# A change to a kernel

A Trainium2 kernel in raw Bass. Each change is traced through the code before it is run; then its result is given, and at the end why.

## The inputs

The reference program's inputs, by name, type and shape:

~~~text
L0_attn_hidden_states: float32 [1, 1024, 512]
L0_attn_wq: float32 [512, 512]
L0_attn_bq: float32 [512]
L0_attn_wk: float32 [512, 512]
L0_attn_bk: float32 [512]
L0_attn_wv: float32 [512, 512]
L0_attn_bv: float32 [512]
L0_attn_wl: float32 [512, 512]
L0_attn_bl: float32 [512]
L0_ffn_gate: float32 [8, 16]
L0_ffn_kernel: float32 [512, 512]
L0_ffn_bias: float32 [512]
L0_ffn_lora_A: float32 [16, 32, 512]
L0_ffn_lora_B: float32 [16, 512, 32]
L0_ffn_lora_A_shared: float32 [32, 512]
L0_ffn_lora_B_shared: float32 [512, 32]
L0_c: float32 [1, 512]
L0_wmod: float32 [512, 3072]
~~~

## The kernel

This version passes the check below. Parts that the changes do not touch are left out, as marked.

~~~python
from contextlib import ExitStack
from concourse import mybir
F32 = mybir.dt.float32
F32R = mybir.dt.float32r
ALU = mybir.AluOpType
ACT = mybir.ActivationFunctionType
AX_X = mybir.AxisListType.X
AX_XY = mybir.AxisListType.XY
P = 128
BANKS = 8
BANK = 512
EPS = 1e-5
GATE_FLOOR = 0.25
WARM = 32
def out_parts(NB, hid):
    parts = [(j, slice(0, hid)) for j in range(NB - 1)]
    return parts + [(NB - 1, slice(0, hid // 2)), (NB - 1, slice(hid // 2, hid))]
def bank_plan(NB, IC, NSH, NCT):
    def half(k, n):
        return range(k * n, (k + 1) * n)
    uses = [("h_t", i, "a") for i in half(0, IC)]
    uses += [("mod_attn", i, "v") for i in range(2)]
    uses += [("wk_t", i, "v") for i in range(IC)]
    uses += [("k", i, "a") for i in half(0, IC)]
    uses += [("wq_t", i, "v") for i in range(IC)]
    uses += [("h_t", i, "a") for i in half(1, IC)]
    uses += [("q", i, "a") for i in half(0, IC)]
    uses += [("mod_ffn", 0, "v"), ("gate_attn", 0, "v"), ("gate_ffn", 0, "v")]
    uses += [("k", i, "a") for i in half(1, IC)]
    uses += [("wv_t", i, "v") for i in range(IC)]
    uses += [("scores", s, "a") for s in half(0, NSH)]
    uses += [("q", i, "a") for i in half(1, IC)]
    uses += [("v", i, "a") for i in half(0, IC)]
    uses += [("scores", s, "a") for s in half(1, NSH)]
    uses += [("v", i, "a") for i in half(1, IC)]
    uses += [("ctx", s, "v") for s in half(0, NSH)]
    uses += [("b_t", i, "a") for i in range(IC)]
    uses += [("as_t", 0, "a"), ("bs_t", 0, "v")]
    uses += [("ctx_t", i, "v") for i in half(0, NCT)]
    uses += [("b_eff", 0, "v"), ("b_eff", 1, "v")]
    uses += [("ctx", s, "v") for s in half(1, NSH)]
    uses += [("h2_t", 0, "a")]
    uses += [("a_eff", 0, "a"), ("ctx_t", NCT, "v"), ("ctx_t", NCT + 1, "v")]
    uses += [("a_eff", 1, "a"), ("ctx_t", NCT + 2, "v"), ("ctx_t", NCT + 3, "v")]
    uses += [("h2_t", 1, "a")]
    uses += [("a_eff", i, "a") for i in range(2, IC)]
    for j in range(NB):
        if 0 < j < NB - 1:
            uses += [("h2_t", j + 1, "a")]
        uses += [("ax", j, "v"), ("out", j, "v")]
    uses += [("out", NB, "v")]
    return uses
def adaln_block(nc, x, wq, bq, wk, bk, wv, bv, gate, kern, bias, lora_a, lora_b, lora_as, lora_bs, cond, wmod, out):
    tokens, hid = x.shape[1], x.shape[2]
    lora_n, rank = lora_a.shape[0], lora_a.shape[1]
    D = 16
    H = hid // D
    NB = tokens // P
    IC = hid // P
    HALF = 2
    SLOT = 4
    NBH = NB // HALF
    SIDE = 2
    STACK = 2
    QUAD = SIDE * STACK
    HT = tokens // HALF
    NG2 = HT // (SLOT * QUAD)
    GP = SIDE * NG2
    GB = BANK // (SLOT * H)
    NSH = NG2 // GB
    NCH = NSH // 2
    CH = 2 * BANK
    RCH = CH // H
    NCT = D // 4
    SCALE = float(D) ** -0.5
    W = IC * hid
    NH = IC * HT
    XN_ACT = range(1, NBH)
    XN_DVE = NB - len(XN_ACT)
    QCOLS = SLOT * H * GP // 4
    assert NB == 8 and IC == 4 and H == 32 and gate.shape[0] == NB and lora_n * rank == hid and rank == 32
    NG = P // rank
    uses = bank_plan(NB, IC, NSH, NCT)
    parts = out_parts(NB, hid)
    use_no = {(s, i): u for u, (s, i, _) in enumerate(uses)}
    with ExitStack() as ctx:
        def sb(name, cols, dt=F32):
            return ctx.enter_context(nc.sbuf_tensor(name, [P, cols], dt))
        def sem(name):
            return ctx.enter_context(nc.semaphore(name))
        KB = 1024
        area = -(-nc.sbuf_base // 32) * 32
        sb("area", 192 * KB // 4)
        def at(name, kb, cols, dt=F32):
            return nc.alloc_sbuf_tensor_at(name, [P, cols], dt, offset=area + kb * KB)[:]
        wm_attn_r = at("wm_attn", 0, 2 * W)
# ... lines 97 to 115 left out
        wk_hi, wk_lo = at("wk_hi", 112, W, F32R), at("wk_lo", 120, W, F32R)
# ... lines 117 to 137 left out
        ones = sb("ones", P)
# ... lines 139 to 144 left out
        silu = sb("silu", 4 * IC)
# ... lines 146 to 151 left out
        rstd = sb("rstd", NB)
# ... lines 153 to 156 left out
        ps = ctx.enter_context(nc.psum_tensor("ps", [P, BANKS * BANK], F32))
        def chunked(reg):
            return reg.rearrange("p (c n) -> p c n", c=IC)
        xn = [t.rearrange("p (j n) -> p j n", j=NBH) for t in x_r]
        xr = [t.rearrange("p (j n) -> p j n", j=NBH) for t in xres_r]
        xr_ds = [t.rearrange("p (s h d) -> p d s h", s=SLOT, d=D) for t in xres_r]
        xn2 = xn2_r.rearrange("p (j n) -> p j n", j=NBH)
        wm_attn = chunked(wm_attn_r)
        wk_nat, wq_nat, wv_nat = chunked(wk_nat_r), chunked(wq_nat_r), chunked(wv_nat_r)
        sign_tmp = wm_next[0][:, 0:hid]
        k_st, q_st, v_st = [stage_k0, stage_k1], [stage_q0, stage_q1], [stage_v0, stage_v1]
        k_n = [t.rearrange("p (n c) -> p c n", c=IC) for t in k_st]
        q_n = [t.rearrange("p (n c g) -> p c n g", n=SLOT * STACK, c=IC) for t in q_st]
        k_sa = [t.rearrange("p (s a n) -> p s a n", s=SLOT, a=STACK) for t in k_st]
        q_sa = [t.rearrange("p (s a n) -> p s a n", s=SLOT, a=STACK) for t in q_st]
# ... lines 172 to 196 left out
        psum_written = sem("psum_written")
        dve_emptied = sem("dve_emptied")
        act_emptied = sem("act_emptied")
        dve_chain = sem("dve_chain")
        pool_chain = sem("pool_chain")
        cond_in = sem("cond_in")
        wm_attn_in = [sem(f"wm_attn_in{c}") for c in range(IC)]
        wm_rest_in = [sem(f"wm_rest_in{c}") for c in range(IC)]
        wm_begun = sem("wm_begun")
        wm_used = sem("wm_used")
        x_in = [sem(f"x_in{j}") for j in range(NB)]
        wk_in = [sem(f"wk_in{c}") for c in range(IC)]
        wq_in = sem("wq_in")
# ... lines 210 to 223 left out
        ident_made = sem("ident_made")
        diag_zero = sem("diag_zero")
        q2_zero = sem("q2_zero")
        w_hi_made = sem("w_hi_made")
# ... lines 228 to 247 left out
        xn_ready = sem("xn_ready")
        shift_ready = sem("shift_ready")
        xn_by_act = sem("xn_by_act")
# ... lines 251 to 262 left out
        ones_made = sem("ones_made")
        eps_made = sem("eps_made")
        def row(s, a):
            return (s % 2 * SLOT + s // 2 * STACK + a) * D
        def bank(stage, i):
            b = use_no[stage, i] % BANKS
            return ps[:, b * BANK:(b + 1) * BANK]
        def written(stage, i):
            return use_no[stage, i] + 1
        def emptied(stage, i):
            u = use_no[stage, i]
            who = uses[u][2]
            return (dve_emptied if who == "v" else act_emptied), sum(1 for w in uses[:u + 1] if w[2] == who)
        block = ctx.enter_context(nc.Block())
        @block.sync
        def _(sp):
            sp.dma_start(silu[:, 0:IC], cond[0].rearrange("(c p) -> p c", p=P),
                         allow_slow_non_contiguous=True).then_inc(cond_in, 16)
            wm = wmod.rearrange("(c p) n -> p c n", p=P)
            x_rows = x[0].rearrange("(j p) n -> p j n", p=P)
            def load_x(j):
                sp.dma_start(xn[j // NBH][:, j % NBH, :], x_rows[:, j, :]).then_inc(x_in[j], 16)
            for j in range(NBH):
                load_x(j)
            for c in range(IC):
                sp.dma_start(wm_attn[:, c, :], wm[:, c, 0:2 * hid]).then_inc(wm_attn_in[c], 16)
            for c in range(IC):
                sp.dma_start(wk_nat[:, c, :],
                             wk.rearrange("(h c d) n -> c d h n", c=IC, d=D)[c]).then_inc(wk_in[c], 16)
            for c in range(IC):
                sp.dma_start(wq_nat[:, c, :],
                             wq.rearrange("(h c d) n -> c d h n", c=IC, d=D)[c]).then_inc(wq_in, 16)
            for j in range(NBH, NB):
                load_x(j)
            def load_wm(chunks):
                for c in chunks:
                    sp.dma_start(([wm_sum] + wm_next)[c], wm[:, c, 2 * hid:6 * hid]).then_inc(wm_rest_in[c], 16)
            load_wm((0, 1))
            for n, bias_row in enumerate((bk, bq)):
                for c in range(IC):
                    sp.dma_start(b_col[:, n * IC + c:n * IC + c + 1],
                                 bias_row.rearrange("(h c d) -> c d h", c=IC, d=D)[c],
                                 allow_slow_non_contiguous=True).then_inc(b_col_in, 16)
            sp.dma_start(b_col[:, 2 * IC:3 * IC], bv.rearrange("(p c) -> p c", c=IC),
                         allow_slow_non_contiguous=True).then_inc(b_col_in, 16)
            sp.dma_start(gate_all, gate.rearrange("b n -> (b n)").partition_broadcast(P)).then_inc(gate_in, 16)
            load_wm((2, 3))
            sp.dma_start(wv_nat, wv.rearrange("(p c) n -> p c n", c=IC)).then_inc(wv_in, 16)
            sp.dma_start(bs_nat, lora_bs.rearrange("(c p) r -> p c r", p=P)).then_inc(lsh_in, 16)
            def to_diagonal(rows, dst, done):
                for s in range(SLOT):
                    for a in range(STACK):
                        sp.dma_start(dst(s, a), rows[:, s, a, :]).then_inc(done, 16)
            def k_to_diagonal(k):
                sp.wait_ge(diag_zero, SLOT * (k + 1))
                sp.wait_ge(*emptied("k", (k + 1) * IC - 1))
                to_diagonal(k_sa[k], lambda s, a: diag_s[k][row(s, a):row(s, a) + D, s, :], k_diag_in[k])
            def q_to_diagonal(k):
                sp.wait_ge(q2_zero, 2 * STACK)
                sp.wait_ge(*emptied("q", (k + 1) * IC - 1))
                to_diagonal(q_sa[k], lambda s, a: q2_a[row(s, a):row(s, a) + D, a, :], q_diag_in[k])
            def v_to_diagonal(k):
                sp.wait_ge(psum_written, written("scores", (k + 1) * NSH - 1))
                sp.wait_ge(*emptied("v", (k + 1) * IC - 1))
                for b in range(SIDE):
                    for a in range(STACK):
                        q = b * STACK + a
                        t = a * SIDE + b
                        sp.dma_start(diag_s[k][H * q:H * (q + 1), t, :], v_q[k][:, t, :]).then_inc(v_diag_in[k], 16)
# ... lines 332 to 352 left out
            def tail_rows(src):
                return src[0:rank, :].bitcast(F32).unsqueeze(1).to_broadcast([rank, NB, hid])
# ... lines 355 to 373 left out
        def _(pool):
# ... lines 375 to 380 left out
            def take_lo(k):
                for i in range(IC):
                    c = slice(i * BANK, (i + 1) * BANK)
                    pool.wait_ge(h_hi_made, k * IC + i + 1)
                    nc.gpsimd.tensor_tensor(hT_lo[k][:, c], h_full[:, c], hT_hi[k][:, c].bitcast(F32),
                                            ALU.subtract).then_inc(h_split, 1)
            def clear(k, quarters):
                for s in quarters:
                    nc.gpsimd.memset(diag_s[k][:, s, :], 0.0).then_inc(diag_zero, 1)
# ... lines 390 to 405 left out
            def shift_rows(c):
                pool.wait_ge(max_ready, c + 1)
                rows = s_rows[c // NCH][:, c % NCH]
                nc.gpsimd.tensor_tensor(rows, rows,
                                        rmax[:, c % 2 * RCH:(c % 2 + 1) * RCH].unsqueeze(2).to_broadcast([P, RCH, H]),
                                        ALU.subtract).then_inc(shifted, 1)
            def normalise_rows(c):
                pool.wait_ge(inv_ready, c + 1)
                rows = s_rows[c // NCH][:, c % NCH]
                nc.gpsimd.tensor_tensor(rows, rows,
                                        rinv[:, c % 2 * RCH:(c % 2 + 1) * RCH].unsqueeze(2).to_broadcast([P, RCH, H]),
                                        ALU.mult).then_inc(normed, 1)
            def gate_ctx(s, n):
                pool.wait_ge(*emptied("ctx", s + n - 1))
                part = ctx_q[:, :, s % NSH * GB:(s % NSH + n) * GB, :]
                nc.gpsimd.tensor_tensor(part, part,
                                        ga_col[:].unsqueeze(1).unsqueeze(1).to_broadcast([P, QUAD, n * GB, D]),
                                        ALU.mult).then_inc(ctx_gated, 1)
# ... lines 424 to 442 left out
            for j in range(NB):
                pool.wait_ge(xn_ready, XN_DVE + j + 1)
                x_j = xr[j // NBH][:, j % NBH, :]
                nc.gpsimd.tensor_tensor(x_j, x_j, bias_bc[:], ALU.add).then_inc(biased, 1)
        @block.scalar
        def _(act):
            def empty(stage, i, dst, src=None):
                act.wait_ge(psum_written, written(stage, i))
                nc.scalar.activation(dst, bank(stage, i) if src is None else src, ACT.Copy).then_inc(act_emptied, 1)
            def clear_q2(n):
                nc.scalar.activation(q2_r[:, n * CH:(n + 1) * CH], ones[:, 0:1].to_broadcast([P, CH]), ACT.Copy,
                                     scale=0.0).then_inc(q2_zero, 1)
            act.wait_ge(ones_made, 1)
            clear_q2(0)
            act.wait_ge(cond_in, 16)
            nc.scalar.activation(silu[:, IC:2 * IC], silu[:, 0:IC], ACT.Exp, scale=-1.0).then_inc(exp_c, 1)
            def take_hi(stage, i, hi):
                act.wait_ge(psum_written, written(stage, i))
                nc.scalar.activation(hi[:, i * BANK:(i + 1) * BANK], bank(stage, i), ACT.Copy).then_inc(w_hi_made, 1)
            def deviations(k, j0, j1):
                act.wait_ge(var_ready, k + 1)
                nc.scalar.activation(std[:, j0:j1], mv[:].rearrange("p (j s) -> p j s", s=2)[:, j0:j1, 1],
                                     ACT.Sqrt, bias=eps[:, 0:1]).then_inc(std_ready, 1)
            def h_t(i):
                act.wait_ge(psum_written, written("h_t", i))
                nc.scalar.activation(h_full[:, i % IC * BANK:(i % IC + 1) * BANK], bank("h_t", i), ACT.Identity,
                                     bias=modc[:, i % IC:i % IC + 1],
                                     scale=modc[:, IC + i % IC:IC + i % IC + 1]).then_inc(act_emptied, 1)
            def h_high_part(i):
                act.wait_ge(*emptied("h_t", i))
                c = slice(i % IC * BANK, (i % IC + 1) * BANK)
                nc.scalar.activation(hT_hi[i // IC][:, c], h_full[:, c], ACT.Copy).then_inc(h_hi_made, 1)
            def project(stage, i, dst, n):
                act.wait_ge(psum_written, written(stage, i))
                c = i % IC
                src = bank(stage, i)
                if stage == "q":
                    src = src.rearrange("p (n g) -> p n g", g=GP)
                nc.scalar.activation(dst[i // IC][:, c], src, ACT.Identity,
                                     bias=b_col[:, n * IC + c:n * IC + c + 1]).then_inc(act_emptied, 1)
            def project_v(i):
                act.wait_ge(psum_written, written("v", i))
                c = i % IC
                nc.scalar.activation(v_n[i // IC][:, c],
                                     bank("v", i).rearrange("p (s q g) -> p s q g", s=SLOT, q=QUAD), ACT.Identity,
                                     bias=b_col[:, 2 * IC + c:2 * IC + c + 1]).then_inc(act_emptied, 1)
# ... lines 489 to 491 left out
                clear_q2(n)
            deviations(0, 0, NBH)
            act.wait_ge(shift_ready, 1)
            for n, j in enumerate(XN_ACT):
                nc.scalar.activation(xn[0][:, j, :], xn[0][:, j, :], ACT.Identity, bias=shift[:, n:n + 1],
                                     scale=rstd[:, j:j + 1]).then_inc(xn_by_act, 1)
            act.wait_ge(*emptied("mod_attn", 0))
            h_t(0)
            h_high_part(0)
            h_t(1)
            act.wait_ge(*emptied("mod_attn", 1))
            for i in range(2, IC):
                h_t(i)
            for i in range(1, IC):
                h_high_part(i)
            clear_q2(2 * STACK - 1)
            deviations(1, NBH, NB)
            act.wait_ge(wm_rest_in[0], 16)
            nc.scalar.activation(wm_sum, wm_sum, ACT.Copy, scale=silu[:, 2 * IC:2 * IC + 1]).then_inc(wm_begun, 1)
            act.wait_ge(b_col_in, 16 * (2 * IC + 1))
            project("k", 0, k_n, 0)
# ... lines 513 to 531 left out
            def scores(c):
                for s in (2 * c, 2 * c + 1):
                    n = s % NSH
                    empty("scores", s, sreg[c // NCH][:, n * BANK:(n + 1) * BANK])
            def exp_chunk(c):
                act.wait_ge(shifted, c + 1)
                rows = s_rows[c // NCH][:, c % NCH]
                nc.scalar.activation(rows, rows, ACT.Exp, scale=SCALE).then_inc(exped, 1)
# ... lines 540 to 551 left out
            def ctx_low_part(s):
                act.wait_ge(psum_written, written("ctx", s))
                n = s % NSH
                nc.scalar.activation(ctx_w[:, :, n * GB * D:(n + 1) * GB * D],
                                     bank("ctx", s).rearrange("p (u q n) -> p u q n", u=2, q=QUAD)[:, 0],
                                     ACT.Copy, scale=half_mask[:, 0:1]).then_inc(ctx_low, 1)
            for c in range(NCH, 2 * NCH):
                scores(c)
# ... lines 560 to 592 left out
            def h2_t(j):
                act.wait_ge(psum_written, written("h2_t", j))
                if j >= NBH:
                    act.wait_ge(psum_written, written("ax", j - NBH))
                    act.wait_ge(h2_split, j - NBH + 1)
                for c in range(IC):
                    ins = nc.scalar.activation(h2F[:, j % NBH, c, :], bank("h2_t", j)[:, c * P:(c + 1) * P],
                                               ACT.Identity, bias=modc[:, 2 * IC + c:2 * IC + c + 1],
                                               scale=modc[:, 3 * IC + c:3 * IC + c + 1])
                    if j == 0 and c < IC - 1:
                        ins.then_inc(h2_begun, 1)
                ins.then_inc(act_emptied, 1)
            def h2_high_part(j):
                act.wait_ge(*emptied("h2_t", j))
                if j >= NBH:
                    act.wait_ge(psum_written, written("out", j - NBH))
                c = slice(j % NBH * hid, (j % NBH + 1) * hid)
                nc.scalar.activation(h2_hi[:, c], h2_full[:, c], ACT.Copy).then_inc(h2_hi_made, 1)
            act.wait_ge(*emptied("mod_ffn", 0))
            def take_a(i):
                act.wait_ge(psum_written, written("a_eff", i))
                src = bank("a_eff", i)[:, 0:NB * rank].rearrange("p (q r l) -> p q l r", q=2, l=NG)
                for u in range(2):
                    ins = nc.scalar.activation(a_cat[i].rearrange("p (q l) u r -> p q l u r", q=2)[:, :, :, u],
                                               src, ACT.Copy)
                ins.then_inc(act_emptied, 1)
# ... lines 619 to 625 left out
            for j in range(NB):
# ... lines 627 to 631 left out
                nc.scalar.activation(ax_parts[:, j % 2 * P:(j % 2 + 1) * P], bank("ax", j)[:, 0:P],
                                     ACT.Copy).then_inc(ax_hi_made, 1)
                if j < 2:
                    deviations(j + 4, 2 * j + 4, 2 * j + 6)
# ... lines 636 to 638 left out
        def _(dve):
            chain = [0]
            def link(ins):
                chain[0] += 1
                ins.then_inc(dve_chain, 1)
                dve.wait_ge(dve_chain, chain[0])
            mv_v = mv[:].rearrange("p (j s) -> p j s", s=2)
            dve.wait_ge(ident_made, 1)
            nc.vector.tensor_reduce(quarter_mask[:], ident[:].rearrange("p (n r) -> p n r", r=rank), AX_X, ALU.add)
            nc.vector.tensor_reduce(half_mask[:], ident[:].rearrange("p (y u h) -> p u y h", u=2, h=H), AX_XY, ALU.add)
            nc.vector.tensor_reduce(rank_mask[:], ident[:].rearrange("p (n r) -> p r n", r=rank), AX_X,
                                    ALU.add).then_inc(masks_made, 1)
            dve.wait_ge(exp_c, 1)
            link(nc.vector.tensor_scalar(silu[:, 2 * IC:3 * IC], silu[:, IC:2 * IC], 1.0, None, ALU.add))
            link(nc.vector.reciprocal(silu[:, 3 * IC:4 * IC], silu[:, 2 * IC:3 * IC]))
            link(nc.vector.tensor_tensor(silu[:, 2 * IC:3 * IC], silu[:, 0:IC], silu[:, 3 * IC:4 * IC], ALU.mult))
            def layer_norm_stats(j0, j1, x_v, arrived=None):
                for j in range(j0, j1):
                    if arrived:
                        dve.wait_ge(arrived[j], 16)
                    ins = nc.vector.bn_stats(stats[:, 6 * j:6 * j + 6], x_v[j // NBH][:, j % NBH, :])
                link(ins)
                for j in range(j0, j1):
                    ins = nc.vector.bn_aggr(mv_v[:, j, :], stats[:, 6 * j:6 * j + 6])
                ins.then_inc(var_ready, 1)
            def normalise(k, j0, j1, dst, x_v):
                dve.wait_ge(std_ready, k + 1)
                link(nc.vector.reciprocal(rstd[:, j0:j1], std[:, j0:j1]))
                for j in range(j0, j1):
                    nc.vector.scalar_tensor_tensor(out=dst(j), in0=x_v[j // NBH][:, j % NBH, :], scalar=mv_v[:, j, 0:1],
                                                   in1=rstd[:, j:j + 1].to_broadcast([P, hid]),
                                                   op0=ALU.subtract, op1=ALU.mult).then_inc(xn_ready, 1)
            weights_taken = [0]
            def take_wk(o):
                dve.wait_ge(psum_written, written("wk_t", o))
                src = bank("wk_t", o).rearrange("p (i n) -> p i n", i=IC)
                hi, lo = (t.rearrange("p (i o n) -> p o i n", i=IC, o=IC)[:, o] for t in (wk_hi, wk_lo))
                nc.vector.tensor_copy(hi, src).then_inc(w_hi_made, 1)
                weights_taken[0] += 1
                dve.wait_ge(w_hi_made, weights_taken[0])
                nc.vector.tensor_tensor(lo, src, hi.bitcast(F32), ALU.subtract).then_inc(dve_emptied, 1)
            def take_lo(stage, i, hi, lo):
                weights_taken[0] += 1
                dve.wait_ge(w_hi_made, weights_taken[0])
                c = slice(i * BANK, (i + 1) * BANK)
                nc.vector.tensor_tensor(lo[:, c], bank(stage, i), hi[:, c].bitcast(F32),
                                        ALU.subtract).then_inc(dve_emptied, 1)
            layer_norm_stats(0, NBH, xn, x_in)
            dve.wait_ge(std_ready, 1)
            link(nc.vector.reciprocal(rstd[:, 0:NBH], std[:, 0:NBH]))
            a = slice(XN_ACT[0], XN_ACT[-1] + 1)
            nc.vector.scalar_tensor_tensor(out=shift[:], in0=mv_v[:, a, 0], scalar=-1.0, in1=rstd[:, a],
                                           op0=ALU.mult, op1=ALU.mult).then_inc(shift_ready, 1)
            dve.wait_ge(wm_attn_in[0], 16)
            link(nc.vector.tensor_scalar(wm_attn[:, 0], wm_attn[:, 0], silu[:, 2 * IC:2 * IC + 1], None, ALU.mult))
            nc.vector.tensor_scalar(xn[0][:, 0, :], xn[0][:, 0, :], mv_v[:, 0, 0:1], rstd[:, 0:1],
                                    ALU.subtract, ALU.mult).then_inc(xn_ready, 1)
            for c in range(1, IC):
                dve.wait_ge(wm_attn_in[c], 16)
                for i in range(1 if c + 1 < IC else 2):
                    total, chunk = wm_attn[:, 0], wm_attn[:, c]
                    if c + 1 == IC:
                        total, chunk = (t.rearrange("p (u i n) -> p u i n", u=2, i=2)[:, :, i] for t in (total, chunk))
                    ins = nc.vector.scalar_tensor_tensor(out=total, in0=chunk,
                                                         scalar=silu[:, 2 * IC + c:2 * IC + c + 1], in1=total,
                                                         op0=ALU.mult, op1=ALU.add)
                    if c + 1 < IC:
                        link(ins)
                    else:
                        ins.then_inc(mod_summed, 1)
            for i in range(2):
                dve.wait_ge(psum_written, written("mod_attn", i))
                nc.vector.tensor_copy(modc[:, 2 * i:2 * i + 2], bank("mod_attn", i)[:, 0:2])
                nc.vector.tensor_scalar(modc[:, IC + 2 * i:IC + 2 * i + 2], bank("mod_attn", i)[:, 2:4], 1.0, None,
                                        ALU.add).then_inc(dve_emptied, 1)
            for o in range(IC):
                take_wk(o)
            layer_norm_stats(NBH, NB, xn, x_in)
            normalise(1, NBH, NB, lambda j: xn[1][:, j - NBH, :], xn)
            dve.wait_ge(gate_in, 16)
            gate_l = gate_all.rearrange("p (m l) -> p m l", l=NG)
            link(nc.vector.tensor_tensor(gate_l, gate_l, quarter_mask[:].unsqueeze(1).to_broadcast([P, NB * IC, NG]),
                                         ALU.mult))
            nc.vector.tensor_reduce(gate_col[:].rearrange("p (c b) -> p b c", c=IC),
                                    gate_all.rearrange("p (b c l) -> p b c l", c=IC, l=NG), AX_X,
                                    ALU.add).then_inc(gate_picked, 1)
            def add_modulation(c):
                dve.wait_ge(wm_rest_in[c], 16)
                nc.vector.scalar_tensor_tensor(out=wm_sum, in0=wm_next[c - 1], scalar=silu[:, 2 * IC + c:2 * IC + c + 1],
                                               in1=wm_sum, op0=ALU.mult, op1=ALU.add).then_inc(wm_used, 1)
                dve.wait_ge(wm_used, c)
            dve.wait_ge(wm_begun, 1)
# ... lines 731 to 737 left out
            nc.vector.tensor_scalar(modc[:, 3 * IC:4 * IC], bank("mod_ffn", 0)[:, IC:2 * IC], 1.0, None,
                                    ALU.add).then_inc(dve_emptied, 1)
            dve.wait_ge(masks_made, 1)
            for name, dst in (("gate_attn", ga_bc), ("gate_ffn", gb_bc)):
                dve.wait_ge(psum_written, written(name, 0))
                link(nc.vector.tensor_scalar(sign_tmp, bank(name, 0), 0.0, 2.0, ALU.is_ge, ALU.mult))
                nc.vector.scalar_tensor_tensor(out=dst[:], in0=sign_tmp, scalar=-1.0, in1=bank(name, 0),
                                               op0=ALU.add, op1=ALU.mult).then_inc(dve_emptied, 1)
                dve.wait_ge(*emptied(name, 0))
                link(nc.vector.tensor_scalar(dst[:], dst[:], GATE_FLOOR, None, ALU.max))
                ins = nc.vector.scalar_tensor_tensor(out=dst[:], in0=sign_tmp, scalar=-1.0, in1=dst[:],
# ... lines 749 to 762 left out
            def row_max(c):
                b = c % 2
                dve.wait_ge(*emptied("scores", 2 * c + 1))
                nc.vector.tensor_reduce(rmax[:, b * RCH:(b + 1) * RCH], s_rows[c // NCH][:, c % NCH], AX_X,
                                        ALU.max).then_inc(max_ready, 1)
            def row_sum(c):
                b = c % 2
                dve.wait_ge(exped, c + 1)
                link(nc.vector.tensor_reduce(rsum[:, b * RCH:(b + 1) * RCH], s_rows[c // NCH][:, c % NCH], AX_X,
                                             ALU.add))
                if c >= 2:
                    dve.wait_ge(normed, c - 1)
                nc.vector.reciprocal(rinv[:, b * RCH:(b + 1) * RCH], rsum[:, b * RCH:(b + 1) * RCH]).then_inc(inv_ready, 1)
            def turn(c):
                dve.wait_ge(normed, c + 1)
                if c % NCH:
                    dve.wait_ge(turned, c)
                k, n = c // NCH, c % NCH
                nc.vector.transpose(p_t[k][:, n * CH:(n + 1) * CH], sreg[k][:, n * CH:(n + 1) * CH]).then_inc(turned, 1)
            def ctx_high_part(s):
                dve.wait_ge(ctx_low, s + 1)
                n = s % NSH
                dst = ctx_w[:, :, n * GB * D:(n + 1) * GB * D]
                nc.vector.scalar_tensor_tensor(
                    out=dst, in0=bank("ctx", s).rearrange("p (u q n) -> p u q n", u=2, q=QUAD)[:, 1],
                    scalar=half_mask[:, 1:2], in1=dst, op0=ALU.mult, op1=ALU.add).then_inc(dve_emptied, 1)
# ... lines 789 to 807 left out
            def add_x(k, banks):
                dve.wait_ge(x_again[k], 16)
                for i in banks:
                    dve.wait_ge(psum_written, written("ctx_t", k * NCT + i))
                    dst = xr_ds[k][:, 4 * i:4 * i + 4]
                    nc.vector.tensor_tensor(dst, bank("ctx_t", k * NCT + i).rearrange("p (d s h) -> p d s h", d=4, h=H),
                                            dst, ALU.add).then_inc(dve_emptied, 1)
            def split_h2(j):
                c = slice(j % NBH * hid, (j % NBH + 1) * hid)
                dve.wait_ge(h2_hi_made, j + 1)
                nc.vector.tensor_tensor(h2_lo[:, c], h2_full[:, c], h2_hi[:, c].bitcast(F32),
                                        ALU.subtract).then_inc(h2_split, 1)
            def to_xn2(j):
                return xn2[:, j % NBH, :]
# ... lines 822 to 841 left out
            for j in range(NB):
                dve.wait_ge(ax_hi_made, j + 1)
                hi, lo = (slice((2 * n + j % 2) * P, (2 * n + j % 2 + 1) * P) for n in range(2))
                nc.vector.tensor_tensor(ax_parts[:, lo], bank("ax", j)[:, 0:P], ax_parts[:, hi].bitcast(F32),
                                        ALU.subtract).then_inc(dve_emptied, 1)
                if j == 1:
                    layer_norm_stats(6, 8, xr)
# ... lines 849 to 854 left out
                for n, (_, cols) in enumerate(parts):
                    if parts[n][0] == j:
# ... lines 857 to 859 left out
                        nc.vector.tensor_tensor(part, bank("out", n)[:, 0:cols.stop - cols.start], gb_bc[:, cols],
                                                ALU.mult).then_inc(out_gated, 1)
                        dve.wait_ge(out_gated, n + 1)
                        nc.vector.tensor_tensor(dst, part, dst, ALU.add).then_inc(dve_emptied, 1)
        @block.tensor
        def _(pe):
            def take(stage, i):
                u = use_no[stage, i]
                if u >= BANKS:
                    pe.wait_ge(*emptied(*uses[u - BANKS][0:2]))
                return bank(stage, i)
            def gate_rows(stage, o0):
                nc.tensor.matmul(take(stage, 0), ones[:], wm_sum[:, o0:o0 + hid],
                                 start=True, stop=True).then_inc(psum_written, 1)
            def transposes(stage, i, blocks):
                dst = take(stage, i)
                for n, src in enumerate(blocks):
                    k, m = src.shape[0], src.shape[1]
                    ins = nc.tensor.transpose(dst[0:m, n * k:(n + 1) * k], src, ident[0:k, 0:k])
                ins.then_inc(psum_written, 1)
            def weight_t(stage, w_nat, chunks):
                for i in chunks:
                    transposes(stage, i, [w_nat[:, c, i * P:(i + 1) * P] for c in range(IC)])
            def split_product(dst, a_hi, a_lo, b_hi, b_lo, start, stop):
                nc.tensor.matmul(dst, a_hi, b_lo, start=start, stop=False)
                nc.tensor.matmul(dst, a_lo, b_hi, start=False, stop=False)
                return nc.tensor.matmul(dst, a_hi, b_hi, start=False, stop=stop)
            def project_part(dst, k, o, c, w_hi, w_lo):
                t = slice(c * BANK, (c + 1) * BANK)
                w = slice(c * hid + o * P, c * hid + (o + 1) * P)
                return split_product(dst, w_hi[:, w], w_lo[:, w], hT_hi[k][:, t], hT_lo[k][:, t], c == 0, c == IC - 1)
            def project(stage, i, w_hi, w_lo):
                dst = take(stage, i)
                for c in range(IC):
                    ins = project_part(dst, i // IC, i % IC, c, w_hi, w_lo)
                ins.then_inc(psum_written, 1)
            def h_t(k):
                for i in range(IC):
                    transposes("h_t", k * IC + i, [xn[k][:, j, i * P:(i + 1) * P] for j in range(NBH)])
            pe.wait_ge(ones_made, 1)
            for n in range(WARM):
                nc.tensor.matmul(bank("wk_t", 1)[:, 0:P], ones[:], ones[:], start=True, stop=True)
            pe.wait_ge(ident_made, 1)
            pe.wait_ge(xn_ready, NBH - len(XN_ACT))
            pe.wait_ge(xn_by_act, len(XN_ACT))
            h_t(0)
            for n in range(WARM // 3):
                nc.tensor.matmul(bank("wk_t", 1)[:, 0:P], ones[:], ones[:], start=True, stop=True)
            for i in range(2):
                pe.wait_ge(mod_summed, i + 1)
                dst = take("mod_attn", i)
                for n in range(IC):
                    o0 = (n // 2 * IC + 2 * i + n % 2) * P
                    ins = nc.tensor.matmul(dst[:, n:n + 1], wm_attn[:, 0, o0:o0 + P], ones[:, 0:1],
                                           start=True, stop=True)
                ins.then_inc(psum_written, 1)
            for o in range(IC):
                pe.wait_ge(wk_in[o], 16)
                transposes("wk_t", o, [wk_nat[:, o, i * P:(i + 1) * P] for i in range(IC)])
            for c in range(IC):
                pe.wait_ge(h_split, c + 1)
                for o in range(IC):
                    if c == 0:
                        pe.wait_ge(*emptied("wk_t", o))
                    ins = project_part(take("k", o) if c == 0 else bank("k", o), 0, o, c, wk_hi, wk_lo)
                    if c == IC - 1:
                        ins.then_inc(psum_written, 1)
            pe.wait_ge(wq_in, 16 * IC)
            weight_t("wq_t", wq_nat, range(IC))
            pe.wait_ge(xn_ready, XN_DVE)
            h_t(1)
            for i in range(IC):
                dst = take("q", i)
                for c in range(IC):
                    if i == 0:
                        pe.wait_ge(*emptied("wq_t", c))
                    ins = project_part(dst, 0, i, c, wq_hi, wq_lo)
                ins.then_inc(psum_written, 1)
# ... lines 938 to 950 left out
            def scores(k):
                pe.wait_ge(k_diag_in[k], 16 * SLOT * STACK)
                pe.wait_ge(q_diag_in[k], 16 * SLOT * STACK)
                for s in range(NSH):
                    dst = take("scores", k * NSH + s)
                    for n in range(GB):
                        for side in range(SIDE):
                            g = side * NG2 + s * GB + n
                            r = slice(side * STACK * H, (side + 1) * STACK * H)
                            ins = nc.tensor.matmul(dst[r, n * P:(n + 1) * P].rearrange("p (e c) -> p e c", c=IC),
                                                   q2_g[:, g], diag_k[k][:, g], start=True, stop=True)
                    ins.then_inc(psum_written, 1)
# ... lines 963 to 976 left out
            for i in range(IC, 2 * IC):
                project("q", i, wq_hi, wq_lo)
            pe.wait_ge(*emptied("wv_t", IC - 1))
            for i in range(IC):
                project("v", i, wv_hi, wv_lo)
# ... lines 982 to 984 left out
            def ctx_t(k, banks):
                pe.wait_ge(ctx_gated, (k + 1) * NSH // 2)
                for i in banks:
                    transposes("ctx_t", k * NCT + i, [ctx_c[:, d] for d in range(4 * i, 4 * i + 4)])
# ... lines 989 to 1004 left out
            def a_eff(chunks):
                for i in chunks:
                    dst = take("a_eff", i)
                    for c in range(IC):
                        ins = nc.tensor.matmul(dst[:, 0:NB * rank], la_nat[:, c, i * P:(i + 1) * P], gmix[:, c, :],
                                               start=(c == 0), stop=(c == IC - 1))
                    ins.then_inc(psum_written, 1)
            def h2_t(j):
                pe.wait_ge(xn_ready, XN_DVE + j + 1)
                transposes("h2_t", j, [xn2[:, j % NBH, c * P:(c + 1) * P] for c in range(IC)])
# ... lines 1015 to 1057 left out
_INS = ["L0_attn_hidden_states", "L0_attn_wq", "L0_attn_bq", "L0_attn_wk", "L0_attn_bk", "L0_attn_wv", "L0_attn_bv",
        "L0_ffn_gate", "L0_ffn_kernel", "L0_ffn_bias", "L0_ffn_lora_A", "L0_ffn_lora_B", "L0_ffn_lora_A_shared",
        "L0_ffn_lora_B_shared", "L0_c", "L0_wmod"]
_OUTS = [((1, 1024, 512), "float32")]
def kernel(**inputs):
# ... lines 1063 to 1068 left out
    for name in _INS:
        a = _np.ascontiguousarray(inputs[name])
        arrays[f"in_{name}_dram"] = a
        args.append(nc.dram_tensor(f"in_{name}_dram", a.shape, _mybir.dt.from_np(a.dtype), kind="ExternalInput").ap())
    for i, (shape, dtype) in enumerate(_OUTS):
        dt = _mybir.dt.from_np(_np.dtype(dtype))
        args.append(nc.dram_tensor(f"out_{i}_dram", shape, dt, kind="ExternalOutput").ap())
# ... lines 1076 to 1079 left out
~~~

## The check

Each version is built for the chip and then run in the instruction-level simulator with its race detector on. The run must end, and the outputs must be finite and agree with the reference within bounds. A version can fail by a data race, a semaphore race, a deadlock, NaN or inf, wrong values, a read of memory that it has not written, or a refusal by the build. The simulator fills memory that was never written with NaN and refuses most reads of bytes that still belong to an earlier tile. The race detector takes semaphore waits and drains, with what follows from them, as order. Queue order serves between TensorE's matmuls and transposes, except in the row-tile case below; on another engine it does not order a compute instruction's write after an earlier compute instruction's read, whatever the distance. It also counts as data races, when nothing orders them, two engines on one PSUM bank and 32-partition quadrant, reads included; two matmuls from different row tiles of one tiling mode into one bank and quadrant; and two Pool instructions in which different Q7 cores both read or both write the same 16 partitions, the cores being counted from each operand's start partition. A wait on an engine's compute instruction covers its earlier compute instructions. Most reads of SBUF or PSUM bytes last written under another tensor's name are refused, padding included.

## Change 1, to the kernel above

~~~diff
--- before.py
+++ after.py
@@ -18,9 +18,8 @@
 def bank_plan(NB, IC, NSH, NCT):
     def half(k, n):
         return range(k * n, (k + 1) * n)
-    uses = [("h_t", i, "a") for i in half(0, IC)]
-    uses += [("mod_attn", i, "v") for i in range(2)]
-    uses += [("wk_t", i, "v") for i in range(IC)]
+    uses = [("mod_attn", 0, "v"), ("h_t", 0, "a"), ("h_t", 1, "a"), ("wk_t", 0, "v"), ("wk_t", 1, "v")]
+    uses += [("h_t", 2, "a"), ("h_t", 3, "a"), ("wk_t", 2, "v"), ("wk_t", 3, "v"), ("mod_attn", 1, "v")]
     uses += [("k", i, "a") for i in half(0, IC)]
     uses += [("wq_t", i, "v") for i in range(IC)]
     uses += [("h_t", i, "a") for i in half(1, IC)]
@@ -162,6 +161,7 @@
         xr_ds = [t.rearrange("p (s h d) -> p d s h", s=SLOT, d=D) for t in xres_r]
         xn2 = xn2_r.rearrange("p (j n) -> p j n", j=NBH)
         wm_attn = chunked(wm_attn_r)
+        wm_attn_i = wm_attn_r.rearrange("p (c u i n) -> p c u i n", c=IC, u=2, i=2)
         wk_nat, wq_nat, wv_nat = chunked(wk_nat_r), chunked(wq_nat_r), chunked(wv_nat_r)
         sign_tmp = wm_next[0][:, 0:hid]
         k_st, q_st, v_st = [stage_k0, stage_k1], [stage_q0, stage_q1], [stage_v0, stage_v1]
@@ -273,6 +273,8 @@
             u = use_no[stage, i]
             who = uses[u][2]
             return (dve_emptied if who == "v" else act_emptied), sum(1 for w in uses[:u + 1] if w[2] == who)
+        def wk_parts(o):
+            return [t.rearrange("p (i o n) -> p o i n", i=IC, o=IC)[:, o] for t in (wk_hi, wk_lo)]
         block = ctx.enter_context(nc.Block())
         @block.sync
         def _(sp):
@@ -284,11 +286,18 @@
                 sp.dma_start(xn[j // NBH][:, j % NBH, :], x_rows[:, j, :]).then_inc(x_in[j], 16)
             for j in range(NBH):
                 load_x(j)
-            for c in range(IC):
-                sp.dma_start(wm_attn[:, c, :], wm[:, c, 0:2 * hid]).then_inc(wm_attn_in[c], 16)
-            for c in range(IC):
+            def load_wm_attn(i):
+                for c in range(IC):
+                    sp.dma_start(wm_attn_i[:, c, :, i], wm[:, c, 0:2 * hid].rearrange("p (u i n) -> p u i n", u=2, i=2)[:, :, i]
+                                 ).then_inc(wm_attn_in[c], 16)
+            def load_wk(c):
                 sp.dma_start(wk_nat[:, c, :],
                              wk.rearrange("(h c d) n -> c d h n", c=IC, d=D)[c]).then_inc(wk_in[c], 16)
+            load_wm_attn(0)
+            for c in range(IC - 1):
+                load_wk(c)
+            load_wm_attn(1)
+            load_wk(IC - 1)
             for c in range(IC):
                 sp.dma_start(wq_nat[:, c, :],
                              wq.rearrange("(h c d) n -> c d h n", c=IC, d=D)[c]).then_inc(wq_in, 16)
@@ -495,14 +504,19 @@
             for n, j in enumerate(XN_ACT):
                 nc.scalar.activation(xn[0][:, j, :], xn[0][:, j, :], ACT.Identity, bias=shift[:, n:n + 1],
                                      scale=rstd[:, j:j + 1]).then_inc(xn_by_act, 1)
+            def wk_high_part(o):
+                act.wait_ge(psum_written, written("wk_t", o))
+                nc.scalar.activation(wk_parts(o)[0], bank("wk_t", o).rearrange("p (i n) -> p i n", i=IC),
+                                     ACT.Copy).then_inc(w_hi_made, 1)
             act.wait_ge(*emptied("mod_attn", 0))
-            h_t(0)
-            h_high_part(0)
-            h_t(1)
+            for i in range(2):
+                h_t(i)
+                h_high_part(i)
+            for o in range(2, IC):
+                wk_high_part(o)
             act.wait_ge(*emptied("mod_attn", 1))
             for i in range(2, IC):
                 h_t(i)
-            for i in range(1, IC):
                 h_high_part(i)
             clear_q2(2 * STACK - 1)
             deviations(1, NBH, NB)
@@ -669,14 +683,10 @@
                                                    in1=rstd[:, j:j + 1].to_broadcast([P, hid]),
                                                    op0=ALU.subtract, op1=ALU.mult).then_inc(xn_ready, 1)
             weights_taken = [0]
-            def take_wk(o):
-                dve.wait_ge(psum_written, written("wk_t", o))
-                src = bank("wk_t", o).rearrange("p (i n) -> p i n", i=IC)
-                hi, lo = (t.rearrange("p (i o n) -> p o i n", i=IC, o=IC)[:, o] for t in (wk_hi, wk_lo))
-                nc.vector.tensor_copy(hi, src).then_inc(w_hi_made, 1)
-                weights_taken[0] += 1
-                dve.wait_ge(w_hi_made, weights_taken[0])
-                nc.vector.tensor_tensor(lo, src, hi.bitcast(F32), ALU.subtract).then_inc(dve_emptied, 1)
+            def wk_low_part(o):
+                hi, lo = wk_parts(o)
+                nc.vector.tensor_tensor(lo, bank("wk_t", o).rearrange("p (i n) -> p i n", i=IC), hi.bitcast(F32),
+                                        ALU.subtract).then_inc(dve_emptied, 1)
             def take_lo(stage, i, hi, lo):
                 weights_taken[0] += 1
                 dve.wait_ge(w_hi_made, weights_taken[0])
@@ -689,30 +699,44 @@
             a = slice(XN_ACT[0], XN_ACT[-1] + 1)
             nc.vector.scalar_tensor_tensor(out=shift[:], in0=mv_v[:, a, 0], scalar=-1.0, in1=rstd[:, a],
                                            op0=ALU.mult, op1=ALU.mult).then_inc(shift_ready, 1)
-            dve.wait_ge(wm_attn_in[0], 16)
-            link(nc.vector.tensor_scalar(wm_attn[:, 0], wm_attn[:, 0], silu[:, 2 * IC:2 * IC + 1], None, ALU.mult))
-            nc.vector.tensor_scalar(xn[0][:, 0, :], xn[0][:, 0, :], mv_v[:, 0, 0:1], rstd[:, 0:1],
-                                    ALU.subtract, ALU.mult).then_inc(xn_ready, 1)
-            for c in range(1, IC):
-                dve.wait_ge(wm_attn_in[c], 16)
-                for i in range(1 if c + 1 < IC else 2):
-                    total, chunk = wm_attn[:, 0], wm_attn[:, c]
-                    if c + 1 == IC:
-                        total, chunk = (t.rearrange("p (u i n) -> p u i n", u=2, i=2)[:, :, i] for t in (total, chunk))
-                    ins = nc.vector.scalar_tensor_tensor(out=total, in0=chunk,
-                                                         scalar=silu[:, 2 * IC + c:2 * IC + c + 1], in1=total,
-                                                         op0=ALU.mult, op1=ALU.add)
+            def sum_modulation(i, chunks):
+                for c in chunks:
+                    dve.wait_ge(wm_attn_in[c], 16 * (i + 1))
+                    total, weight = wm_attn_i[:, 0, :, i], silu[:, 2 * IC + c:2 * IC + c + 1]
+                    if c == 0:
+                        ins = nc.vector.scalar_tensor_tensor(out=total, in0=total, scalar=weight, op0=ALU.mult,
+                                                             in1=ones[:, 0:1].unsqueeze(1).to_broadcast([P, 2, hid // 2]),
+                                                             op1=ALU.mult)
+                    else:
+                        ins = nc.vector.scalar_tensor_tensor(out=total, in0=wm_attn_i[:, c, :, i], scalar=weight, in1=total,
+                                                             op0=ALU.mult, op1=ALU.add)
                     if c + 1 < IC:
                         link(ins)
                     else:
                         ins.then_inc(mod_summed, 1)
-            for i in range(2):
+            sum_modulation(0, [0])
+            nc.vector.tensor_scalar(xn[0][:, 0, :], xn[0][:, 0, :], mv_v[:, 0, 0:1], rstd[:, 0:1],
+                                    ALU.subtract, ALU.mult).then_inc(xn_ready, 1)
+            sum_modulation(0, range(1, IC))
+            def take_modulation(i):
                 dve.wait_ge(psum_written, written("mod_attn", i))
                 nc.vector.tensor_copy(modc[:, 2 * i:2 * i + 2], bank("mod_attn", i)[:, 0:2])
                 nc.vector.tensor_scalar(modc[:, IC + 2 * i:IC + 2 * i + 2], bank("mod_attn", i)[:, 2:4], 1.0, None,
                                         ALU.add).then_inc(dve_emptied, 1)
-            for o in range(IC):
-                take_wk(o)
+            take_modulation(0)
+            for o in range(2):
+                dve.wait_ge(psum_written, written("wk_t", o))
+                link(nc.vector.tensor_copy(wk_parts(o)[0], bank("wk_t", o).rearrange("p (i n) -> p i n", i=IC)))
+                wk_low_part(o)
+            sum_modulation(1, range(2))
+            weights_taken[0] += 1
+            dve.wait_ge(w_hi_made, weights_taken[0])
+            wk_low_part(2)
+            sum_modulation(1, range(2, IC))
+            weights_taken[0] += 1
+            dve.wait_ge(w_hi_made, weights_taken[0])
+            wk_low_part(3)
+            take_modulation(1)
             layer_norm_stats(NBH, NB, xn, x_in)
             normalise(1, NBH, NB, lambda j: xn[1][:, j - NBH, :], xn)
             dve.wait_ge(gate_in, 16)
@@ -893,19 +917,10 @@
                 for c in range(IC):
                     ins = project_part(dst, i // IC, i % IC, c, w_hi, w_lo)
                 ins.then_inc(psum_written, 1)
-            def h_t(k):
-                for i in range(IC):
+            def h_t(k, chunks):
+                for i in chunks:
                     transposes("h_t", k * IC + i, [xn[k][:, j, i * P:(i + 1) * P] for j in range(NBH)])
-            pe.wait_ge(ones_made, 1)
-            for n in range(WARM):
-                nc.tensor.matmul(bank("wk_t", 1)[:, 0:P], ones[:], ones[:], start=True, stop=True)
-            pe.wait_ge(ident_made, 1)
-            pe.wait_ge(xn_ready, NBH - len(XN_ACT))
-            pe.wait_ge(xn_by_act, len(XN_ACT))
-            h_t(0)
-            for n in range(WARM // 3):
-                nc.tensor.matmul(bank("wk_t", 1)[:, 0:P], ones[:], ones[:], start=True, stop=True)
-            for i in range(2):
+            def modulation(i):
                 pe.wait_ge(mod_summed, i + 1)
                 dst = take("mod_attn", i)
                 for n in range(IC):
@@ -913,21 +928,44 @@
                     ins = nc.tensor.matmul(dst[:, n:n + 1], wm_attn[:, 0, o0:o0 + P], ones[:, 0:1],
                                            start=True, stop=True)
                 ins.then_inc(psum_written, 1)
-            for o in range(IC):
+            def wk_t(o):
                 pe.wait_ge(wk_in[o], 16)
                 transposes("wk_t", o, [wk_nat[:, o, i * P:(i + 1) * P] for i in range(IC)])
-            for c in range(IC):
+            def k_part(o, c):
                 pe.wait_ge(h_split, c + 1)
+                if c == 0:
+                    pe.wait_ge(*emptied("wk_t", o))
+                ins = project_part(take("k", o) if c == 0 else bank("k", o), 0, o, c, wk_hi, wk_lo)
+                if c == IC - 1:
+                    ins.then_inc(psum_written, 1)
+            pe.wait_ge(ones_made, 1)
+            for n in range(WARM):
+                nc.tensor.matmul(bank("wk_t", 1)[:, 0:P], ones[:], ones[:], start=True, stop=True)
+            pe.wait_ge(ident_made, 1)
+            modulation(0)
+            pe.wait_ge(xn_ready, NBH - len(XN_ACT))
+            pe.wait_ge(xn_by_act, len(XN_ACT))
+            h_t(0, range(2))
+            wk_t(0)
+            wk_t(1)
+            h_t(0, range(2, IC))
+            wk_t(2)
+            for o in range(IC - 1):
+                k_part(o, 0)
+            wk_t(IC - 1)
+            k_part(0, 1)
+            modulation(1)
+            k_part(1, 1)
+            k_part(2, 1)
+            k_part(IC - 1, 0)
+            k_part(IC - 1, 1)
+            for c in range(2, IC):
                 for o in range(IC):
-                    if c == 0:
-                        pe.wait_ge(*emptied("wk_t", o))
-                    ins = project_part(take("k", o) if c == 0 else bank("k", o), 0, o, c, wk_hi, wk_lo)
-                    if c == IC - 1:
-                        ins.then_inc(psum_written, 1)
+                    k_part(o, c)
             pe.wait_ge(wq_in, 16 * IC)
             weight_t("wq_t", wq_nat, range(IC))
             pe.wait_ge(xn_ready, XN_DVE)
-            h_t(1)
+            h_t(1, range(IC))
             for i in range(IC):
                 dst = take("q", i)
                 for c in range(IC):
~~~

### Trace

1. The hunks in order.
 - `bank_plan`: the first ten uses are reordered. `mod_attn 0` is use 0, `h_t 0,1` are 1-2, `wk_t 0,1` are 3-4, `h_t 2,3` are 5-6, `wk_t 2,3` are 7-8, `mod_attn 1` is 9. `k` starts at 10 as before.
 - `wm_attn_i`: a five-dimension view of `wm_attn_r`. `wk_parts`: the hi/lo views of `wk_hi`, `wk_lo`.
 - SP: each `wm_attn` chunk comes in two DMAs on `wm_attn_in[c]`; `wk_nat` loads go between them.
 - ACT: `wk_high_part` for o=2,3; the order of `h_t` and `h_high_part` changes.
 - DVE: `wk_low_part`, `sum_modulation`, `take_modulation`, reordered; `w_hi_made` counts change.
 - PE: `modulation`, `wk_t`, `k_part`, `h_t` with chunks; order follows the plan.

2. Does PE publish in plan order? PE issues `modulation(0)`, h_t 0,1, wk_t 0,1, h_t 2,3, wk_t 2, `k_part(0..2, 0)`, wk_t 3, `k_part(0,1)`, `modulation(1)`, and the remaining k parts. Only the last part of each k (`c == IC - 1`) increments `psum_written`, in o order. The increments run 1 to 10 in plan order, then 11-14 for k. It matches `written`.

3. Emptying counts. DVE entries are mod0=1, wk0=2, wk1=3, wk2=4, wk3=5, mod1=6. DVE code runs `take_modulation(0)`, wk 0, wk 1, `wk_low_part(2)`, `wk_low_part(3)`, `take_modulation(1)`, the same order. ACT entries are h_t 0..3 = 1..4, and the code keeps that order. From use 10 onward both totals are as before.

4. Bank reuse. wk3 (use 8) takes bank 0 after mod0; mod1 (9) takes bank 1 after h_t 0; k0 takes bank 2 after h_t 1; k1 bank 3 after wk0; k2 bank 4 after wk1; k3 bank 5 after h_t 2. wq_t 0..3 take banks 6, 7, 0, 1 after h_t 3, wk2, wk3, mod1. Each is waited for in `take`. The warm-up matmuls write bank 4, later filled by wk_t 1 from the same engine, so queue order serves. The k groups interleave, but each owns a bank, so no `start` clears another's bits.

5. Is there a cycle of waits? `k_part(2,0)` needs wk2 emptied: DVE needs `w_hi_made` 1, from ACT's `wk_high_part(2)` after wk_t 2, already issued by PE. wk_t 3 follows; ACT's second increment lets DVE run `wk_low_part(3)`. `k_part(0,1)` needs `h_split` 2, from h_high parts 0 and 1, which ACT does before `wk_high_part`. `modulation(1)` needs `mod_summed` 2, from DVE's second sum, which waits on DMAs and on the ACT work above. ACT then waits for mod1 emptied, and h_t 2,3 follow; `k_part(3,0)` needs h_t 2 emptied, which ACT supplies. No cycle shows.

6. `w_hi_made`: DVE no longer increments it. ACT's first two increments are for wk 2 and 3, and `weights_taken` is 1 then 2 at the matching waits. Later `take_lo` calls continue from 2. ACT's read of a wk_t bank is ordered before DVE's read by that wait, so no bank conflict arises there. For o=0,1 the `link` waits for the copy before `wk_low_part` reads hi.

7. New operand: `ones[:, 0:1].unsqueeze(1).to_broadcast([P, 2, hid // 2])` on DVE. Its shape is [128, 2, 256], as is `total`. DVE prints no wait for `ones_made` here, so is the read ordered? DVE waited for `exp_c`, whose increment is on an ACT instruction issued after `act.wait_ge(ones_made, 1)`. That carries the order. In-place `total` has identical addresses for in0 and out, and `x * weight * 1` keeps the value.

8. Halves: for i=0 `modulation` reads o0 = 0, 128, 512, 640; `wm_attn_i[:, 0, :, 0]` covers columns 0-255 and 512-767. For i=1 it reads 256, 384, 768, 896, the other half. PE reading half 0 while DVE writes half 1 touches disjoint columns. `h_t(0)` and `h_t(1)` use modc columns 0,1 and 4,5, written by `take_modulation(0)`; h_t 2,3 wait for mod1.

9. Now the loads. `load_wm_attn(0)` issues four DMAs, c=0..3, each `.then_inc(wm_attn_in[c], 16)`. Three wk loads follow, then `load_wm_attn(1)` issues four more onto the same four semaphores. The printed SP code has no wait between the two calls. So `wm_attn_in[c]` goes 0 to 32 from two DMAs that can both be in flight.

10. The first consumer: `dve.wait_ge(wm_attn_in[c], 16 * (i + 1))`. For i=0, c=0 it waits for 16. Which increments can meet it? The first DMA's sixteen, or some from the first and the rest from the second. The Trainium skill's DMA page says a DMA's sixteen increments come one per engine as the engines finish independently, completion is not FIFO per issuing engine, and two DMAs in flight on one semaphore let a wait pass before the earlier one has landed. Here 10 from half 0 plus 6 from half 1 meets 16 with part of half 0 missing.

11. Could something close this? DVE's passing of the 16-wait gates nothing on SP: SP issues the second DMA without waiting for DVE. The three wk loads between them are not waited on by SP either. Issue order on SP is not completion order. The suspicion stands for c=0..3 at i=0. The second wait, 32, needs all increments and is sound.

12. Other shared semaphores: `wq_in` is waited at `16 * IC`, the full total of its four DMAs; `b_col_in` at 16·9, all nine of its loads; `wk_in[o]` and `x_in[j]` have one DMA each. Only `wm_attn_in` is waited at an intermediate value with a later DMA unordered.

13. `load_wk` puts chunk 3 last, and PE waits `wk_in[3]` before `wk_t(3)`, fine. Who else uses the `wm_attn` region later is in left-out lines, and nothing rests on it.

14. Weighing: banks, counts and wait order hold. The one fault found is the wait for 16 on `wm_attn_in[c]`, which increments of two unordered DMAs can meet. That is a semaphore race, present on every build because it follows from the structure, and a detector that tracks increments should meet it at DVE's first such wait. The same gap leaves the DVE read of half 0 unordered with its DMA, so a data-race report is the second possibility. The forecast is a semaphore race.

Verdict before the run: it fails with a semaphore race (chance of passing: 6 in 100).

### Result

The version failed with a semaphore race.

~~~text
SemaphoreRace: DVE (I-731) waits for semaphore $106 wm_attn_in0 >= 16, which can be met by SP (I-110) (incremented it to 16) and also by SP (I-117) (incremented it to 32): on hardware the wait may pass after either.
~~~

## Trying a fix

Step 10 found this fault: DVE's wait for wm_attn_in0 >= 16 counts I-110, chunk 0's first-half load, but I-117, its second-half load, is unordered and reaches 32. Each half needs its own semaphore, for all four chunks, which keeps SP free of waits.

~~~diff
--- before.py
+++ after.py
@@ -201,5 +201,5 @@
         pool_chain = sem("pool_chain")
         cond_in = sem("cond_in")
-        wm_attn_in = [sem(f"wm_attn_in{c}") for c in range(IC)]
+        wm_attn_in = [sem(f"wm_attn_in{c}") for c in range(2 * IC)]
         wm_rest_in = [sem(f"wm_rest_in{c}") for c in range(IC)]
         wm_begun = sem("wm_begun")
@@ -290,5 +290,5 @@
                 for c in range(IC):
                     sp.dma_start(wm_attn_i[:, c, :, i], wm[:, c, 0:2 * hid].rearrange("p (u i n) -> p u i n", u=2, i=2)[:, :, i]
-                                 ).then_inc(wm_attn_in[c], 16)
+                                 ).then_inc(wm_attn_in[i * IC + c], 16)
             def load_wk(c):
                 sp.dma_start(wk_nat[:, c, :],
@@ -702,5 +702,5 @@
             def sum_modulation(i, chunks):
                 for c in chunks:
-                    dve.wait_ge(wm_attn_in[c], 16 * (i + 1))
+                    dve.wait_ge(wm_attn_in[i * IC + c], 16)
                     total, weight = wm_attn_i[:, 0, :, i], silu[:, 2 * IC + c:2 * IC + c + 1]
                     if c == 0:
~~~

Each of the eight semaphores now receives one load, so a wait for 16 can be met only by the half it guards. Indexes 0 to 3 serve half 0 and 4 to 7 half 1. Four more semaphores should fit. The main risk is a fault hidden until now, such as reuse of a region ordered by the old mod_attn and wk_t sequence in left-out lines; the printed counts and waits hold. Chance of passing: 84 in 100.

The patched version passed the check.

The run confirms the cause and, in the simulator, the rest of the change; the patched version was not run on a chip. The patch cures the fault: each half of a chunk has its own semaphore, and no load waits for another. It gives up no overlap and no part of the change, only four more semaphores, which the build accepted. The forecast's hidden fault in left-out lines did not show.

## Why change 1 failed

The rule is on the Trainium skill's DMA page: a DMA's sixteen increments arrive separately, and two DMAs in flight on one semaphore can meet a wait before the first has landed. A chip would be harmed too (not run): `sum_modulation(0, ...)` could read columns not yet loaded. In the passing kernel each `wm_attn_in[c]` had one DMA, so its wait for 16 needed the whole of that load.

The trace in hindsight. Steps 9 to 11 decided it, and they hold. Recounted: banks of `k` 2 to 5 and of `wq_t` 6, 7, 0, 1; DVE empties 1 to 6; `b_col_in` 9 loads; offsets 0, 128, 512, 640. The "Only" of step 12 holds for the printed lines. Step 13 left later use of the `wm_attn` region to left-out lines; the check of the patched version found no fault there. That pass also bears out, in the simulator, the order of waits in step 5, the `ones` operand in step 7 and the halves in step 8. The possible data race of step 14 is the same gap; the patched version does not have it.

To carry over. When two DMAs increment one semaphore, as after a load is split in two, check whether a consumer waits for the first one's count alone. That is safe only if the second DMA's increments are ordered after that wait or after the first one's increments. Otherwise give each DMA its own semaphore, or let the consumer wait for the total of both.
